# A change to a kernel

A Trainium2 kernel in Tile for eight cores. Each change is traced through the code before it is run; then its result is given, and at the end why.

## The inputs

From the reference program:

~~~python
kernel_name = 'mk_prb_d1_jaxref_r8_a50ee6'
~~~

The reference program's inputs, by name, type and shape, before any split over the cores:

~~~text
L0_attn_x: bfloat16 [4, 512, 128]
L0_attn_ln1_g: bfloat16 [128]
L0_attn_ln1_b: bfloat16 [128]
L0_attn_ln2_g: bfloat16 [128]
L0_attn_ln2_b: bfloat16 [128]
L0_attn_W_qkv: bfloat16 [128, 384]
L0_attn_W_O: bfloat16 [128, 128]
L0_attn_b_O: bfloat16 [128]
L0_attn_W_ug: bfloat16 [128, 256]
L0_attn_b_ug: bfloat16 [256]
L0_attn_B_w: bfloat16 [128, 128]
L0_attn_A: bfloat16 [128]
L0_attn_C_w: bfloat16 [128, 128]
L0_attn_mlp_W1: bfloat16 [128, 512]
L0_attn_mlp_b1: bfloat16 [512]
L0_attn_mlp_W2: bfloat16 [512, 128]
L0_attn_mlp_b2: bfloat16 [128]
L0_ffn_router_ln_w: bfloat16 [128]
L0_ffn_router_ln_b: bfloat16 [128]
L0_ffn_router_w: bfloat16 [128, 8]
L0_ffn_router_b: bfloat16 [8]
L0_ffn_exp_ln_w: bfloat16 [8, 128]
L0_ffn_exp_ln_b: bfloat16 [8, 128]
L0_ffn_w1: bfloat16 [8, 128, 512]
L0_ffn_b1: bfloat16 [8, 512]
L0_ffn_w2: bfloat16 [8, 512, 128]
L0_ffn_b2: bfloat16 [8, 128]
L0_ffn_out_ln_w: bfloat16 [128]
L0_ffn_out_ln_b: bfloat16 [128]
~~~

## The kernel

This version passes the check below.

~~~python
import numpy as np
import ml_dtypes
import concourse.bass as bass
from concourse import mybir
A = mybir.ActivationFunctionType
ALU = mybir.AluOpType
AX = mybir.AxisListType
BF = mybir.dt.bfloat16
F32 = mybir.dt.float32
U32 = mybir.dt.uint32
ET = mybir.EngineType
EPS = 1e-5
NEG = -1.0e30
def input_shard_spec():
    return {"L0_attn_x": (("core_a", "core_b"), None, None)}
def _tables():
    c = np.arange(128)
    ident = np.eye(128, dtype=np.float32)
    qsel = (c[:, None] % 32 == c[None, :] % 32).astype(np.float32)
    hmask = ((c[:, None] // 8) % 4 == np.arange(4)[None, :]).astype(np.float32)
    iota = np.tile(np.arange(8, dtype=np.float32)[None, :], (128, 1))
    j = np.arange(512)
    sel = -(c[:, None] % 32 == 2 * (j[None, :] // 128) + (j[None, :] % 128) // 64).astype(np.float32)
    cst = np.concatenate([qsel, hmask, iota], axis=1)
    q = c[:, None] % 32
    kk = np.arange(64)[None, :]
    band = (kk > q) & (kk <= q + 32)
    m = np.where(band, 0.0, NEG).astype(np.float32)
    m0 = np.where(band & (kk >= 32), 0.0, NEG).astype(np.float32)
    dyn = np.zeros((2, 128, 1026), np.float32)
    for h in range(2):
        for b in range(8):
            dyn[h, :, b * 64:(b + 1) * 64] = m0 if (h == 0 and b == 0) else m
        dyn[h, :, 512] = float(h)
        dyn[h, 0:32, 514:1026] = dyn[h, 0:32, 0:512]
        dyn[h, 32:64, 514:1026] = sel[0:32]
    bf = ml_dtypes.bfloat16
    return ident.astype(bf), cst.astype(bf), dyn.astype(bf)
def kernel(tc, ins, outs):
    nc = tc.nc
    I = {k.replace("L0_", ""): v for k, v in ins.items()}
    out = outs[0]
    id_np, cst_np, dyn_np = _tables()
    id_d = nc.inline_tensor(id_np, name="id_tab")
    cst_d = nc.inline_tensor(cst_np, name="cst_tab")
    dyn_d = nc.inline_tensor(dyn_np, name="dyn_tab")
    PE, ACT, DVE, POOL, SP = nc.tensor, nc.scalar, nc.vector, nc.gpsimd, nc.sync
    with tc.sbuf_pool(name="sb", bufs=1) as sb, tc.psum_pool(name="ps", bufs=1) as ps, \
            tc.manual_schedule(engines={ET.PE, ET.Activation, ET.DVE, ET.Pool, ET.SP}):
        def T(shape, dt, name):
            return sb.tile(shape, dt, name=name)
        def bank(tag, bufs, shape=(128, 512), dt=F32, name=None):
            return ps.tile(list(shape), dt, tag=tag, bufs=bufs, name=name or tag)
        def vrow(k):
            return I[k].rearrange("(a d) -> a d", a=1)
        pid = SP.partition_id()
        half = pid % 2
        x0 = I["attn_x"][0]
        x_t = T([128, 4, 128], BF, "x_t")
        ident = T([128, 128], BF, "ident")
        rows1 = T([128, 128], BF, "rows1")
        rowsB = T([128, 128], BF, "rowsB")
        rowsC = T([128, 128], BF, "rowsC")
        b1r = T([128, 512], BF, "b1r")
        mb1r = T([128, 512], BF, "mb1r")
        epst = T([128, 6], F32, "epst")
        mx = [T([128, 32], BF, f"mx{g}") for g in range(4)]
        rq = [T([128, 128], BF, f"rq{g}") for g in range(4)]
        wide = T([128, 512], BF, "wide")
        cst = T([128, 140], BF, "cst")
        DVE.memset(wide[:], 0.0)
        DVE.memset(rows1[:], 0.0)
        DVE.memset(rowsB[:], 0.0)
        DVE.memset(epst[:, 0:1], EPS)
        DVE.memset(epst[:, 1:2], EPS * EPS)
        DVE.memset(epst[:, 2:4], -0.5)
        DVE.memset(epst[:, 4:5], float(np.log(2.0)))
        DVE.memset(rowsC[:], 0.0)
        DVE.memset(b1r[:], 0.0)
        DVE.memset(mb1r[:], 0.0)
        for g in range(4):
            DVE.memset(mx[g][:], 0.0)
        for g in range(4):
            DVE.memset(rq[g][:], 0.0)
        RB = dict(rlw=0, rlb=1, A=2, b_ug=3, ew=5, eb=13)
        RC = dict(ln2_g=0, ln2_b=1, b_O=2, mb2=3, rb=4)
        ACT.dma_start(out=x_t[:, 0:2, :], in_=x0[0:256, :].rearrange("(p a) d -> p a d", a=2))
        ACT.dma_start(out=ident[:], in_=id_d[:, :])
        ACT.dma_start(out=rows1[0:1, :], in_=vrow("attn_ln1_g"))
        ACT.preload_act_table_set("natural_log_exp_and_others")
        SP.dma_start(out=x_t[:, 2:4, :], in_=x0[bass.ds(half * 256, 256), :].rearrange("(p a) d -> p a d", a=2))
        SP.dma_start(out=rows1[1:2, :], in_=vrow("attn_ln1_b"))
        wqkv = T([128, 384], BF, "wqkv")
        SP.dma_start(out=wqkv[:], in_=I["attn_W_qkv"][:, :])
        SP.dma_start(out=cst[:], in_=cst_d[:, :])
        dyn = T([128, 1026], BF, "dyn")
        SP.dma_start(out=dyn[:], in_=dyn_d[bass.ds(half, 1), :, :].rearrange("a p f -> p (a f)"))
        POOL.dma_start(out=rowsB[0:1, :], in_=vrow("ffn_router_ln_w"))
        POOL.dma_start(out=rowsB[1:2, :], in_=vrow("ffn_router_ln_b"))
        POOL.dma_start(out=rowsB[5:13, :], in_=I["ffn_exp_ln_w"][:, :])
        POOL.dma_start(out=rowsB[13:21, :], in_=I["ffn_exp_ln_b"][:, :])
        POOL.dma_start(out=rowsB[2:3, :], in_=vrow("attn_A"))
        POOL.dma_start(out=rowsB[3:5, :], in_=I["attn_b_ug"].rearrange("(a d) -> a d", d=128))
        wug = T([128, 256], BF, "wug")
        SP.dma_start(out=wug[:], in_=I["attn_W_ug"][:, :])
        bw = T([128, 128], BF, "bw")
        SP.dma_start(out=bw[:], in_=I["attn_B_w"][:, :])
        rw_b = T([128, 8], BF, "rw_b")
        SP.dma_start(out=rw_b[:], in_=I["ffn_router_w"][:, :])
        SP.dma_start(out=b1r[0:8, :], in_=I["ffn_b1"][:, :])
        SP.dma_start(out=mb1r[0:1, :], in_=vrow("attn_mlp_b1"))
        w1 = T([128, 8, 512], BF, "w1")
        w2 = T([128, 8, 4, 128], BF, "w2")
        w1v = I["ffn_w1"].rearrange("e h i -> h e i")
        w2v = I["ffn_w2"].rearrange("e (p c) h -> p e c h", c=4)
        def ldw1(e):
            SP.dma_start(out=w1[:, e:e + 2, :], in_=w1v[:, e:e + 2, :])
        def ldw2(e):
            SP.dma_start(out=w2[:, e:e + 2], in_=w2v[:, e:e + 2])
        ldw1(0)
        SP.dma_start(out=rowsC[4:5, 0:8], in_=vrow("ffn_router_b"))
        wo = T([128, 128], BF, "wo")
        SP.dma_start(out=wo[:], in_=I["attn_W_O"][:, :])
        cwc = T([128, 2, 128], BF, "cwc")
        SP.dma_start(out=cwc[:, 0, :], in_=I["attn_C_w"][:, :])
        SP.dma_start(out=rowsC[2:3, :], in_=vrow("attn_b_O"))
        ldw1(2)
        SP.dma_start(out=rowsC[0:1, :], in_=vrow("attn_ln2_g"))
        SP.dma_start(out=rowsC[1:2, :], in_=vrow("attn_ln2_b"))
        ldw2(0)
        b2t = T([8, 128], BF, "b2t")
        SP.dma_start(out=b2t[:], in_=I["ffn_b2"][:, :])
        ldw1(4)
        mw1 = T([128, 512], BF, "mw1")
        SP.dma_start(out=mw1[:], in_=I["attn_mlp_W1"][:, :])
        ldw2(2)
        mw2 = T([128, 4, 128], BF, "mw2")
        SP.dma_start(out=mw2[:], in_=I["attn_mlp_W2"].rearrange("(p c) h -> p c h", c=4))
        ldw1(6)
        ldw2(4)
        ldw2(6)
        owb = T([128, 3, 128], BF, "owb")
        SP.dma_start(out=owb[:, 2, :], in_=vrow("attn_mlp_b2").to_broadcast([128, 128]))
        SP.dma_start(out=owb[:, 0, :], in_=vrow("ffn_out_ln_w").to_broadcast([128, 128]))
        SP.dma_start(out=owb[:, 1, :], in_=vrow("ffn_out_ln_b").to_broadcast([128, 128]))
        va = T([128, 4, 16, 2, 9], BF, "va")
        st = T([128, 4, 6], F32, "st")
        mv = T([128, 4, 2], F32, "mv")
        rA = T([128, 4], F32, "rA")
        r1 = T([128, 2], F32, "r1")
        xhf = T([128, 2, 128], F32, "xhf")
        xhb = T([128, 2, 128], BF, "xhb")
        identf = T([128, 128], F32, "identf")
        POOL.tensor_copy(identf[:], ident[:])
        POOL.memset(va[:], 0.0)
        cf = T([128, 12], F32, "cf")
        POOL.tensor_copy(cf[:], cst[:, 128:140])
        POOL.memset(va[0:64, :, :, 0, 8], 1.0)
        POOL.memset(va[64:128, :, :, 1, 8], 1.0)
        hmask, iota = cf[:, 0:4], cf[:, 4:12]
        qsel = cst[:, 0:128]
        wdr = T([128, 128], BF, "wdr")
        rwf = T([128, 8], F32, "rwf")
        flag = T([128, 1], F32, "flag")
        def stats(h):
            for t in (2 * h, 2 * h + 1):
                DVE.bn_stats(st[:, t, :], x_t[:, t, :])
            for t in (2 * h, 2 * h + 1):
                DVE.bn_aggr(mv[:, t, :], st[:, t, :])
            lnv = T([128, 2], F32, f"lnv{h}")
            ACT.activation(lnv[:], mv[:, 2 * h:2 * h + 2, 1], A.Ln, scale=1.0 + EPS, bias=epst[:, 1:2])
            ACT.activation(rA[:, 2 * h:2 * h + 2], lnv[:], A.Exp, scale=-0.5)
        stats(0)
        stats(1)
        for t in (1, 0):
            DVE.tensor_scalar(xhb[:, t, :], x_t[:, t, :], mv[:, t, 0:1], rA[:, t:t + 1], op0=ALU.subtract, op1=ALU.mult)
        Sg = [bank("a", 4, (128, 512), F32, f"S{g}") for g in range(4)]
        for _ in range(8):
            PE.matmul(Sg[3][:], wide[:, 0:128], wide[:], start=True, stop=True)
        lnv1 = T([128, 2], F32, "lnv1")
        ACT.activation(lnv1[:], mv[:, 2:4, 1], A.Ln, scale=1.0, bias=epst[:, 0:1])
        ACT.activation(r1[:], lnv1[:], A.Exp, scale=-0.5, bias=epst[:, 4:5])
        colp = bank("m", 1, (128, 128), BF, "colp")
        PE.transpose(colp[:], rows1[:], ident[:])
        cols1 = T([128, 2], F32, "cols1")
        xTp = bank("h", 3, (128, 2, 128), BF, "xTp")
        for t in (1, 0):
            PE.transpose(xTp[:, t, :], xhb[:, t, :], ident[:])
        xTo = bank("h", 3, (128, 2, 128), F32, "xTo")
        for t in range(2):
            DVE.tensor_scalar(xhf[:, t, :], x_t[:, 2 + t, :], mv[:, 2 + t, 0:1], rA[:, 2 + t:3 + t], op0=ALU.subtract, op1=ALU.mult)
            PE.transpose(xTo[:, t, :], xhf[:, t, :], identf[:])
            if t == 0:
                DVE.tensor_copy(cols1[:], colp[:, 0:2])
        colBp = bank("m", 1, (128, 128), BF, "colBp")
        PE.transpose(colBp[:], rowsB[:], ident[:])
        xa = T([128, 512], BF, "xa")
        nat = lambda ap: ap.rearrange("p (q a) -> p a q", a=2)
        ACT.activation(nat(xa[:, 0:256]), xTp[:], A.Identity, scale=cols1[:, 0:1], bias=cols1[:, 1:2])
        DVE.tensor_scalar(nat(xa[:, 256:512]), xTo[:], cols1[:, 0:1], cols1[:, 1:2], op0=ALU.mult, op1=ALU.add)
        cols = T([128, 21], F32, "cols")
        DVE.tensor_copy(cols[:], colBp[:, 0:21])
        xhT = T([128, 256], BF, "xhT")
        for _ in range(2):
            PE.matmul(Sg[3][:], wide[:, 0:128], wide[:], start=True, stop=True)
        for g in range(4):
            POOL.tensor_copy(rq[g][0:32, :], qsel[0:32, :])
        POOL.tensor_tensor(wdr[:], bw[:], wug[:, 0:128], op=ALU.add)
        POOL.tensor_copy(flag[:], dyn[:, 512:513])
        POOL.tensor_copy(rwf[:], rw_b[:])
        def dummy(t, n):
            o = t[:].rearrange("p a b -> p (a b)") if len(t.shape) == 3 else t[:]
            for _ in range(n):
                PE.matmul(o, wide[:, 0:128], wide[:], start=True, stop=True)
        def col(name, j=0):
            return cols[:, RB[name] + j:RB[name] + j + 1]
        ib = lambda r: ident[:, r:r + 1].to_broadcast([128, 128])
        qps = [bank(g, n, (128, 4, 32), F32, "qp" + g) for g, n in (("m", 1), ("h", 3))]
        for i in range(2):
            PE.matmul(qps[i][:].rearrange("p b q -> p (b q)"), wqkv[:, 0:128], xa[:, 256 + 128 * i:384 + 128 * i], start=True, stop=True)
        kp = bank("h", 3, (128, 288), F32, "kp")
        PE.matmul(kp[:], wqkv[:, 128:256], xa[:, 224:512], start=True, stop=True)
        xn2 = T([128, 2, 128], BF, "xn2")
        def xn2_op(t):
            DVE.tensor_scalar(xn2[:, t, :], x_t[:, 2 + t, :], mv[:, 2 + t, 0:1], r1[:, t:t + 1], op0=ALU.subtract, op1=ALU.mult)
        xn2_op(0)
        qeA = T([128, 4, 4, 32], BF, "qeA")
        qeB = T([128, 4, 4, 32], BF, "qeB")
        kT = T([128, 288], BF, "kT")
        for h4 in range(4):
            ACT.mul(qeA[:, :, h4, :], qps[0][:], hmask[:, h4:h4 + 1])
        DVE.tensor_tensor(qeB[:], qps[1][:].unsqueeze(2).to_broadcast([128, 4, 4, 32]), hmask.unsqueeze(1).unsqueeze(3).to_broadcast([128, 4, 4, 32]), op=ALU.mult)
        DVE.tensor_copy(kT[:], kp[:])
        def qe(gs, b):
            t = qeA if b < 4 else qeB
            return t[gs, b % 4, :, :].rearrange("p h q -> p (h q)")
        dummy(Sg[3], 3)
        for g in range(4):
            gs = slice(32 * g, 32 * g + 32)
            PE.matmul(Sg[g][:], qsel[gs, :], dyn[gs, 0:512], start=True, stop=False, tile_position=(32 * g, 0))
        xn2_op(1)
        for b in range(8):
            for g in range(4):
                gs = slice(32 * g, 32 * g + 32)
                PE.matmul(Sg[g][:, b * 64:(b + 1) * 64], qe(gs, b), kT[gs, b * 32:b * 32 + 64], start=False, stop=(b == 7), tile_position=(32 * g, 0))
        ACT.copy(xhT[:], xTo[:].rearrange("p a q -> p (a q)"))
        xr = T([128, 256], F32, "xr")
        ACT.activation(xr[:], xTo[:].rearrange("p a q -> p (a q)"), A.Identity, scale=col("rlw"), bias=col("rlb"))
        vp = bank("h", 3, (128, 4, 128), F32, "vp")
        for b in range(8):
            c0 = (b % 2) * 64
            PE.matmul(vp[c0:c0 + 64, b // 2, :], xa[:, 224 + 32 * b:288 + 32 * b], wqkv[:, 256:384], start=True, stop=True, tile_position=(0, c0))
        b1p = bank("h", 3, (128, 4, 9), F32, "b1p")
        for c in range(4):
            PE.matmul(b1p[:, c, 0:8], b1r[:, c::4], ident[:, 0:8], start=True, stop=True)
            PE.matmul(b1p[:, c, 8:9], mb1r[:, c::4], ident[:, 0:1], start=True, stop=True)
        b1c = T([128, 4, 9], F32, "b1c")
        def va_copy(i, copy):
            rs = slice(64 * i, 64 * i + 64)
            copy(va[rs, :, :, i, 0:8], vp[rs, :, :].rearrange("p b (h d) -> p b h d", d=8))
        xes, hes = {}, {}
        def prep(e):
            xe = sb.tile([128, 256], BF, tag="xe", bufs=8, name=f"xe{e}")
            POOL.tensor_scalar(xe[:], xhT[:], col("ew", e), col("eb", e), op0=ALU.mult, op1=ALU.add)
            hes[e] = sb.tile([128, 4, 256], BF, tag="he", bufs=8, name=f"he{e}")
            xes[e] = xe
        hps = {}
        def on_act(e, j):
            return (2 * e + j) % 8 in (1, 3, 4, 5, 6, 7)
        def up_pe(e, j, hp=None):
            if hp is None:
                hp = bank("h", 3, (128, 2, 256), F32, "hp")
            hps[e, j] = hp
            oa = on_act(e, j)
            for c in range(2):
                cc = 2 * j + c
                if not oa:
                    PE.matmul(hp[:, c, :], b1r[:, cc::4], ident[:, e:e + 1].to_broadcast([128, 256]), start=True, stop=False)
                PE.matmul(hp[:, c, :], w1[:, e, cc::4], xes[e][:], start=oa, stop=True)
        def up_act(e, j):
            hp = hps[e, j]
            if on_act(e, j):
                for c in range(2):
                    cc = 2 * j + c
                    ACT.activation(hes[e][:, cc, :], hp[:, c, :], A.Gelu, bias=b1c[:, cc, e:e + 1])
            else:
                ACT.activation(hes[e][:, 2 * j:2 * j + 2, :], hp[:], A.Gelu)
        def up(e, j):
            up_pe(e, j)
            up_act(e, j)
        pT = T([128, 4, 4, 128], BF, "pT")
        Tg, mxps = [], []
        def st_a(g):
            mxp = bank("m", 1, (128, 128), F32, f"mxp{g}")
            PE.matmul(mxp[32:64, :], mx[g][:], ident[:], start=True, stop=True, tile_position=(0, 32))
            ACT.copy(rq[g][32:64, :], mxp[32:64, :])
        def st_blk(g):
            gs = slice(32 * g, 32 * g + 32)
            Tg.append(bank("a", 4, (128, 4, 128), F32, f"ST{g}"))
            for b in range(8):
                c0 = (b % 2) * 64
                PE.matmul(Tg[g][c0:c0 + 64, b // 2, :], kT[gs, b * 32:b * 32 + 64], qe(gs, b), start=(b < 2), stop=False, tile_position=(32 * g, c0))
        def st_b_pe(g):
            for p in range(4):
                PE.matmul(Tg[g][:, p, :], dyn[:, 514 + p * 128:642 + p * 128], rq[g][:], start=False, stop=(p == 3))
        def st_b_act(g):
            ACT.activation(pT[:, g, :, :], Tg[g][:], A.Exp, scale=float(8 ** -0.5))
        ovs = []
        def pv(g):
            if not ovs:
                ovs.append(bank("a", 4, (128, 16, 2, 9), F32, "ov"))
            for h4 in range(4):
                for p in range(4):
                    h = 4 * g + h4
                    PE.matmul(ovs[0][32 * p:32 * p + 32, h], pT[:, g, p, h4 * 32:h4 * 32 + 32], va[:, p, h], start=True, stop=True, tile_position=(0, 32 * p))
        dp = bank("h", 3, (128, 512), F32, "dp")
        PE.matmul(dp[:], wdr[:], xa[:], start=True, stop=False)
        PE.matmul(dp[:], rowsB[:], ident[:, RB["b_ug"]:RB["b_ug"] + 1].to_broadcast([128, 512]), start=False, stop=True)
        for g in range(4):
            DVE.tensor_reduce(mx[g][:, 0:8], Sg[g][:].rearrange("p (b k) -> p b k", k=64), axis=AX.X, op=ALU.max)
            if g == 0:
                DVE.tensor_copy(b1c[:], b1p[:])
        va_copy(0, DVE.tensor_copy)
        va_copy(1, DVE.tensor_copy)
        colC = T([128, 2], F32, "colC")
        prep(0)
        POOL.tensor_scalar(cwc[:, 1, :], cwc[:, 0, :], -1.0, None, op0=ALU.mult)
        for e in range(1, 8):
            prep(e)
        st_a(0)
        st_blk(0)
        st_a(1)
        st_b_pe(0)
        st_b_act(0)
        gp = bank("h", 3, (128, 2, 128), F32, "gp")
        for t in range(2):
            PE.matmul(gp[:, t, :], xa[:, 256 + t:512:2], wug[:, 128:256], start=True, stop=False)
            PE.matmul(gp[:, t, :], ib(RB["b_ug"] + 1), rowsB[:], start=False, stop=True)
        st_blk(1)
        st_a(2)
        st_b_pe(1)
        st_b_act(1)
        st_blk(2)
        st_a(3)
        st_b_pe(2)
        st_b_act(2)
        st_blk(3)
        st_b_pe(3)
        st_b_act(3)
        ACT.preload_act_table_set("gelu_and_others")
        colCp = bank("m", 1, (128, 128), BF, "colCp")
        PE.transpose(colCp[:], rowsC[:], ident[:])
        sT0 = T([128, 256], F32, "sT0")
        s0 = T([128, 1], F32, "s0")
        sT = T([128, 256], BF, "sT")
        DVE.tensor_tensor_scan(sT0[:], col("A").to_broadcast([128, 256]), dp[:, 0:256], 0.0, op0=ALU.mult, op1=ALU.add)
        DVE.tensor_scalar(s0[:], sT0[:, 255:256], flag[:], None, op0=ALU.mult)
        DVE.tensor_tensor_scan(sT[:], col("A").to_broadcast([128, 256]), dp[:, 256:512], s0[:], op0=ALU.mult, op1=ALU.add)
        pv(0)
        pv(1)
        up_pe(0, 0)
        pv(2)
        th = T([128, 2, 128], F32, "th")
        ACT.activation(th[:], gp[:], A.Tanh, scale=0.5)
        up_act(0, 0)
        pm = [bank("a", 4, (128, 2, 128), F32, f"pm{t}") for t in range(2)]
        for t in range(2):
            PE.matmul(pm[t][:].rearrange("p a d -> p (a d)"), sT[:, t::2], cwc[:].rearrange("p a d -> p (a d)"), start=True, stop=False)
            PE.matmul(pm[t][:], ib(RC["b_O"]), rowsC[:].unsqueeze(1).to_broadcast([128, 2, 128]), start=False, stop=False)
            PE.matmul(pm[t][:, 0, :], ident[:], xn2[:, t, :], start=False, stop=False)
        pv(3)
        lp = bank("h", 3, (128, 2, 8), F32, "lp")
        PE.matmul(lp[:], ib(RC["rb"]), rowsC[:, 0:8].unsqueeze(1).to_broadcast([128, 2, 8]), start=True, stop=False)
        for t in range(2):
            PE.matmul(lp[:, t, :], xr[:, t * 128:(t + 1) * 128], rwf[:], start=False, stop=(t == 1))
        up_pe(0, 1)
        up_act(0, 1)
        ov = ovs[0]
        rec = T([128, 16, 2], F32, "rec")
        DVE.reciprocal(rec[:], ov[:, :, :, 8])
        ob = T([128, 2, 128], BF, "ob")
        tg = T([128, 2], F32, "tg")
        DVE.tensor_copy(colC[:], colCp[:, 0:2])
        oTp = bank("m", 1, (128, 256), BF, "oTp")
        for t in range(2):
            DVE.tensor_tensor(ob[:, t, :].rearrange("p (h d) -> p h d", d=8), ov[:, :, t, 0:8], rec[:, :, t].unsqueeze(2).to_broadcast([128, 16, 8]), op=ALU.mult)
            PE.transpose(oTp[:, t * 128:(t + 1) * 128], ob[:, t, :], ident[:])
        lg = T([128, 2, 8], F32, "lg")
        m8 = T([128, 2, 8], F32, "m8")
        i8 = T([128, 2, 8], U32, "i8")
        DVE.tensor_copy(lg[:], lp[:])
        oT = T([128, 256], BF, "oT")
        DVE.tensor_copy(oT[:].rearrange("p (c b q) -> p b c q", b=2, q=32), oTp[:].rearrange("p (b c q) -> p b c q", b=2, q=32))
        for t in range(2):
            DVE.max(m8[:, t, :], lg[:, t, :])
        for u in range(2):
            DVE.max_index(i8[:, u, :], m8[:, u, :], lg[:, u, :])
        dm = T([128, 2], F32, "dm")
        DVE.tensor_tensor(dm[:], m8[:, :, 0], m8[:, :, 1], op=ALU.subtract)
        ACT.activation(tg[:], dm[:], A.Tanh, scale=0.5)
        idf = T([128, 2, 2], F32, "idf")
        DVE.tensor_copy(idf[:], i8[:, :, 0:2])
        gw = T([128, 2, 2], F32, "gw")
        oh = T([128, 2, 2, 8], F32, "oh")
        gate = T([128, 2, 8], F32, "gate")
        DVE.tensor_tensor(oh[:], iota.unsqueeze(1).unsqueeze(1).to_broadcast([128, 2, 2, 8]), idf[:].unsqueeze(3).to_broadcast([128, 2, 2, 8]), op=ALU.is_equal)
        def gates():
            DVE.tensor_scalar(gw[:, :, 0], tg[:], 0.5, 0.5, op0=ALU.mult, op1=ALU.add)
            DVE.tensor_scalar(gw[:, :, 1], tg[:], -0.5, 0.5, op0=ALU.mult, op1=ALU.add)
            DVE.tensor_tensor(oh[:], oh[:], gw[:].unsqueeze(3).to_broadcast([128, 2, 2, 8]), op=ALU.mult)
            DVE.tensor_tensor(gate[:], oh[:, :, 0, :], oh[:, :, 1, :], op=ALU.add)
        for t in range(2):
            PE.matmul(pm[t][:], oT[:, t::2], wo[:].unsqueeze(1).to_broadcast([128, 2, 128]), start=False, stop=True)
        up(1, 0)
        x1 = T([128, 2, 128], F32, "x1")
        st2 = T([128, 2, 6], F32, "st2")
        mv2 = T([128, 2, 2], F32, "mv2")
        rr2 = T([128, 2], F32, "rr2")
        for t in range(2):
            DVE.tensor_tensor(x1[:, t, :], pm[t][:, 1, :], th[:, t, :], op=ALU.mult)
        for t in range(2):
            DVE.tensor_tensor(x1[:, t, :], pm[t][:, 0, :], x1[:, t, :], op=ALU.add)
        for t in range(2):
            DVE.bn_stats(st2[:, t, :], x1[:, t, :])
        for t in range(2):
            DVE.bn_aggr(mv2[:, t, :], st2[:, t, :])
        DVE.tensor_scalar(rr2[:], mv2[:, :, 1], 4.0 * EPS, None, op0=ALU.add)
        POOL.tensor_tensor(rr2[:], rr2[:], epst[:, 2:4], op=ALU.pow)
        gates()
        gateb = T([128, 2, 8], BF, "gateb")
        POOL.tensor_copy(gateb[:], gate[:])
        acc = T([128, 2, 128], F32, "acc")
        def down(e):
            eo = [bank("a", 4, (128, 128), F32, f"eo{t}") for t in range(2)]
            for c in range(4):
                for t in range(2):
                    PE.matmul(eo[t][:], hes[e][:, c, t * 128:(t + 1) * 128], w2[:, e, c, :], start=(c == 0), stop=(c == 3))
            for t in range(2):
                if e == 0:
                    DVE.tensor_scalar(acc[:, t, :], eo[t][:], gate[:, t, e:e + 1], None, op0=ALU.mult)
                else:
                    DVE.scalar_tensor_tensor(acc[:, t, :], eo[t][:], gate[:, t, e:e + 1], acc[:, t, :], op0=ALU.mult, op1=ALU.add)
        up(1, 1)
        up(2, 0)
        up(2, 1)
        up(3, 0)
        down(0)
        up(3, 1)
        down(1)
        hb = T([128, 2, 128], BF, "hb")
        hTp = bank("m", 1, (128, 256), BF, "hTp")
        for t in range(2):
            DVE.tensor_scalar(hb[:, t, :], x1[:, t, :], mv2[:, t, 0:1], rr2[:, t:t + 1], op0=ALU.subtract, op1=ALU.mult)
            PE.transpose(hTp[:, t * 128:(t + 1) * 128], hb[:, t, :], ident[:])
        hT = T([128, 256], BF, "hT")
        DVE.tensor_scalar(hT[:], hTp[:], colC[:, 0:1], colC[:, 1:2], op0=ALU.mult, op1=ALU.add)
        up(4, 0)
        up(4, 1)
        down(2)
        gTp = bank("m", 1, (8, 256), BF, "gTp")
        for t in range(2):
            PE.transpose(gTp[:, t * 128:(t + 1) * 128], gateb[:, t, :], ident[:])
        gT = T([8, 256], BF, "gT")
        DVE.tensor_copy(gT[:], gTp[:])
        mh = T([128, 4, 256], BF, "mh")
        def mlp_up(j):
            hp = bank("h", 3, (128, 2, 256), F32, "mhp")
            for c in range(2):
                PE.matmul(hp[:, c, :], mw1[:, 2 * j + c::4], hT[:], start=True, stop=True)
            for c in range(2):
                ACT.activation(mh[:, 2 * j + c, :], hp[:, c, :], A.Gelu, bias=b1c[:, 2 * j + c, 8:9])
        mlp_up(0)
        mlp_up(1)
        down(3)
        bp = bank("m", 1, (128, 2, 128), F32, "bp")
        for t in range(2):
            PE.matmul(bp[:, t, :], gT[:, t * 128:(t + 1) * 128], b2t[:], start=True, stop=True)
        DVE.tensor_tensor(acc[:], acc[:], bp[:], op=ALU.add)
        up(5, 0)
        up(5, 1)
        down(4)
        mo = bank("m", 1, (128, 2, 128), F32, "mo")
        for t in range(2):
            for c in range(4):
                PE.matmul(mo[:, t, :], mh[:, c, t * 128:(t + 1) * 128], mw2[:, c, :], start=(c == 0), stop=(c == 3))
        xx1 = T([128, 2, 128], F32, "xx1")
        s3 = T([128, 2, 128], F32, "s3")
        xob = T([128, 2, 128], F32, "xob")
        obf = owb[:, 1, :].unsqueeze(1).to_broadcast([128, 2, 128])
        POOL.tensor_tensor(xob[:], x_t[:, 2:4, :], obf, op=ALU.add)
        POOL.tensor_tensor(xob[:], xob[:], owb[:, 2, :].unsqueeze(1).to_broadcast([128, 2, 128]), op=ALU.add)
        DVE.scalar_tensor_tensor(xx1[:], x1[:], 0.5, xob[:], op0=ALU.mult, op1=ALU.add)
        up(6, 0)
        up(6, 1)
        down(5)
        up(7, 0)
        up(7, 1)
        DVE.tensor_tensor(s3[:], mo[:], xx1[:], op=ALU.add)
        down(6)
        down(7)
        st3 = T([128, 2, 6], F32, "st3")
        mv3 = T([128, 2, 2], F32, "mv3")
        rr3 = T([128, 2], F32, "rr3")
        f = T([128, 2, 128], F32, "f")
        fin = T([128, 2, 128], BF, "fin")
        for t in range(2):
            DVE.bn_stats(st3[:, t, :], acc[:, t, :])
        for t in range(2):
            DVE.bn_aggr(mv3[:, t, :], st3[:, t, :])
        DVE.tensor_scalar(rr3[:], mv3[:, :, 1], EPS, None, op0=ALU.add)
        POOL.tensor_tensor(rr3[:], rr3[:], epst[:, 2:4], op=ALU.pow)
        for t in range(2):
            DVE.scalar_tensor_tensor(f[:, t, :], acc[:, t, :], mv3[:, t, 0:1], owb[:, 0, :], op0=ALU.subtract, op1=ALU.mult)
        for t in range(2):
            DVE.scalar_tensor_tensor(fin[:, t, :], f[:, t, :], rr3[:, t:t + 1], s3[:, t, :], op0=ALU.mult, op1=ALU.add)
        every = T([128, 8, 256], BF, "every")
        with tc.collective(replica_groups=[list(range(8))], shared_outs=[every[:]], sems=1) as cc:
            (recv,) = cc.sems
            inc = cc.remote_dma_broadcast_einops(every[:], fin[:].rearrange("p a d -> p (a d)"), remote_sem=recv, repeat="R p f -> S p R f")
            cc.wait_inc(recv, inc, acquire=[every[:]])
        ov_ = out.rearrange("b (h p a) d -> p (b h) (a d)", h=2, a=2)
        SP.dma_start(out=ov_[:, 0:4], in_=every[:, 0:4])
        ACT.dma_start(out=ov_[:, 4:8], in_=every[:, 4:8])
~~~

## The check

Each version is built for the chip and then run in the instruction-level simulator with its race detector on. The run must end, and the outputs must be finite and agree with the reference within bounds. A version can fail by a data race, a semaphore race, a deadlock, NaN or inf, wrong values, a read of memory that it has not written, or a refusal by the build. The simulator fills memory that was never written with NaN and refuses most reads of bytes that still belong to an earlier tile. Tile gives a tile its slot at its first write; tiles of one tag take their slots in the order in which the code first writes them, while other ready work may be reordered; a deadlock over slots is found when the kernel is built.

## Change 1, to the kernel above

~~~diff
--- before.py
+++ after.py
@@ -2,6 +2,7 @@
 import ml_dtypes
 import concourse.bass as bass
 from concourse import mybir
+from concourse.libnrt import CoreAddress, get_dma_mask_from_physical, logical_to_physical_core_id
 A = mybir.ActivationFunctionType
 ALU = mybir.AluOpType
 AX = mybir.AxisListType
@@ -513,11 +514,21 @@
             DVE.scalar_tensor_tensor(f[:, t, :], acc[:, t, :], mv3[:, t, 0:1], owb[:, 0, :], op0=ALU.subtract, op1=ALU.mult)
         for t in range(2):
             DVE.scalar_tensor_tensor(fin[:, t, :], f[:, t, :], rr3[:, t:t + 1], s3[:, t, :], op0=ALU.mult, op1=ALU.add)
+        finf = fin[:].rearrange("p a d -> p (a d)")
         every = T([128, 8, 256], BF, "every")
         with tc.collective(replica_groups=[list(range(8))], shared_outs=[every[:]], sems=1) as cc:
             (recv,) = cc.sems
-            inc = cc.remote_dma_broadcast_einops(every[:], fin[:].rearrange("p a d -> p (a d)"), remote_sem=recv, repeat="R p f -> S p R f")
-            cc.wait_inc(recv, inc, acquire=[every[:]])
+            for arm in tc.SwitchCoreId([ET.Pool], n=128):
+                base, r = arm.logical - arm.logical % 8, arm.logical % 8
+                phys = [logical_to_physical_core_id(base + k, arm.node_id_4) for k in range(8)]
+                masks = [get_dma_mask_from_physical(phys[k], phys[0]) for k in range(8)]
+                if r:
+                    to = CoreAddress.from_physical(phys[0])
+                    cc.remote_dma(every[:, r, :], finf, remote_sem=recv, pid=to.pnc, routing_id=to.rid, dma_engine_mask=masks[r])
+                else:
+                    cc.wait_entry_barrier(synchronizes=[every[:]])
+                    cc.wait_inc(recv, sum(bin(m).count("1") for m in masks[1:]), acquire=[every[:]])
         ov_ = out.rearrange("b (h p a) d -> p (b h) (a d)", h=2, a=2)
-        SP.dma_start(out=ov_[:, 0:4], in_=every[:, 0:4])
+        SP.dma_start(out=ov_[:, 0], in_=finf)
+        SP.dma_start(out=ov_[:, 1:4], in_=every[:, 1:4])
         ACT.dma_start(out=ov_[:, 4:8], in_=every[:, 4:8])
~~~

### Trace

1. The hunks in order.
 - The import adds `CoreAddress`, `get_dma_mask_from_physical` and `logical_to_physical_core_id`.
 - `finf` names the [128, 256] BF view of `fin`.
 - The broadcast and its unconditional `wait_inc` become a `SwitchCoreId` on Pool. Arms with r≠0 issue one `remote_dma` into core 0's `every[:, r, :]`; arms with r=0 wait on the entry barrier and on `recv`.
 - The first SP output DMA splits into `ov_[:, 0]` from `finf` and `ov_[:, 1:4]` from `every[:, 1:4]`. The ACT DMA for slots 4 to 7 is unchanged.
 - No PSUM bank or pool tag changes. `every` and `recv` keep their names.

2. Names. `finf = fin[:].rearrange("p a d -> p (a d)")` is a view and takes no slot. Its bytes come from the two `scalar_tensor_tensor` writes into `fin[:, t, :]`, t=0 and t=1, both on DVE. The remote DMA on Pool and the SP store both read `fin` after those writes as traced in the code, so Tile has a dependency for each. The view is fully written on every core.

3. Shapes. `every[:, r, :]` is [128, 256] BF, which equals `finf`: 512 bytes per partition. `ov_` is [p, 8, 256], so `ov_[:, 0]` is [128, 256] and matches `finf`, while `ov_[:, 1:4]` is [128, 3, 256] and matches `every[:, 1:4]`. All transfers are plain BF to BF, so there is no cast, and SP and ACT may issue them. The three output DMAs cover slots 0, 1–3 and 4–7 without overlap. No shape fault is found.

4. Arms by hand, logical cores 0 to 7, base 0.
 - Core 0: r=0, no send, waits.
 - Core 1: r=1, sends to `phys[0]` at `every[:, 1, :]` with `masks[1]`.
 - Core 4: r=4, sends to slot 4 with `masks[4]`.
 - Core 7: r=7, sends to slot 7 with `masks[7]`.
 - Core 8, if there were one, would have base 8; with `n=128` the arms merely cover more ids than these eight.
 
 Each arm's destination slot is distinct, so the seven remote writes do not overlap.

5. Is the semaphore count met on core 0? The wait is for `sum(bin(m).count("1") for m in masks[1:])`, one per engine bit in each of the seven senders' masks. Each sender passes the same `masks[r]`, computed by the same expression. If a remote DMA adds one per engine in its mask, the total equals the wait exactly, and reaching it requires all seven to finish. The printed lines do not show the increment that `remote_dma` makes, and the Trainium skill does not say it for this call. The sum is a complete total rather than a partial threshold, so no subset of senders could meet it under that rule. No ambiguous wait is visible.

6. Can a sender write before core 0 is ready? Core 0 calls `cc.wait_entry_barrier(synchronizes=[every[:]])`. The sender arms show no explicit barrier call. Whether `remote_dma` includes it lies inside the builder and is not shown. `every` has its own name in a pool of `bufs=1`, so no earlier tile's live bytes share a named slot with it, and nothing on core 0 writes or reads it before the wait. An early arrival would therefore not destroy data. Core 0's read of slots 1–7 follows `acquire=[every[:]]`. That side closes.

7. Who writes `every` on cores 1 to 7? In the old code the broadcast put every core's `fin` into every core's `every`, all eight slots. In the new code every send is addressed to `CoreAddress.from_physical(phys[0])`. On core 1 the only transfer naming `every` before the stores is the source-side `remote_dma`, whose destination lies on core 0. No memset touches `every`. So on core 1 all eight slots remain unwritten, and the same holds on cores 4 and 7.

8. Are the stores restricted to core 0? `SP.dma_start(out=ov_[:, 0], in_=finf)`, `SP.dma_start(out=ov_[:, 1:4], in_=every[:, 1:4])` and `ACT.dma_start(out=ov_[:, 4:8], in_=every[:, 4:8])` stand outside the `SwitchCoreId` loop, at the outer indentation. Every core runs them. On cores 1–7 the second and third read 7 × 512 bytes per partition that nothing wrote; the simulator's fill makes these NaN, and they go straight into `out`.

9. Slot 0 on those cores. `ov_[:, 0]` takes the local `finf`. On core 0 that is rank 0's block, which is right. On core 3 it is rank 3's block stored at rank 0's place, which is finite and wrong. Both effects leave only core 0 with a right `out`.

10. Could the per-core `out` of cores 1–7 be ignored? The printed program declares only an input shard spec; the previous version filled the whole `out` on each core. Which core's copy is compared is not printed. If only core 0's copy counts and the DMA of NaN is tolerated, the version gets through, since core 0's data is complete. The check text says that the outputs must be finite, without exempting any core.

11. Neighbours. Pool's preceding work is the `pow` into `rr3`; the switch follows it on that queue. On core 0 SP can store `finf` ahead of the receive, because it does not read `every`. ACT and SP wait on Pool's acquire through Tile. Nothing forms a cycle: core 0 waits on senders, and senders wait at most for the cores' entry signals, which do not depend on `recv`.

12. Weighing. Core 0's gather appears sound. The certain event on every schedule is that cores 1–7 read never-written slots of `every` and store NaN in `out`; the wrong slot 0 comes beside it. The same bytes could be reported as an unwritten read, but the fill makes NaN in the output the likeliest first symptom. The forecast is failure by NaN, with real uncertainty over whether only core 0's copy is compared.

Verdict before the run: it produces NaN or inf (chance of passing: 36 in 100).

### Result

The version read memory that it had not written, or went out of bounds.

~~~text
concourse.bass_interp.WorkerFailure: Worker process crashed during simulation: 2 (exit code 1), 3 (exit code 1), 4 (exit code 1), 5 (exit code 1), 6 (exit code 1), 8 (exit code 1)
Worker 2 raised RuntimeError: Attempt to read data for sbuf tensor every_838 (id: 114) accessed memory that's uninitialized
(The other workers' errors are in this exception's `raised`, and on stderr.)
~~~

## Trying a fix

Steps 7 and 8 found this. `every_838` (id 114) is the tile `every`; worker 2, the one quoted, reads it unwritten in a store outside the switch. Workers 3 to 6 and 8 also died. Only the gathering core may store, so all three stores need a branch.

~~~diff
--- before.py
+++ after.py
@@ -530,5 +530,7 @@
                     cc.wait_inc(recv, sum(bin(m).count("1") for m in masks[1:]), acquire=[every[:]])
         ov_ = out.rearrange("b (h p a) d -> p (b h) (a d)", h=2, a=2)
-        SP.dma_start(out=ov_[:, 0], in_=finf)
-        SP.dma_start(out=ov_[:, 1:4], in_=every[:, 1:4])
-        ACT.dma_start(out=ov_[:, 4:8], in_=every[:, 4:8])
+        for arm in tc.SwitchCoreId([ET.SP, ET.Activation], n=128):
+            if arm.logical % 8 == 0:
+                SP.dma_start(out=ov_[:, 0], in_=finf)
+                SP.dma_start(out=ov_[:, 1:4], in_=every[:, 1:4])
+                ACT.dma_start(out=ov_[:, 4:8], in_=every[:, 4:8])
~~~

Cores 1 to 7 no longer read `every`, and core 0 reads slots 1 to 7 after the announced count. The count, tiles and remote writes stay. The new risks are a switch over two queues with empty arms, and above all a comparison of every core's `out`, which cores 1 to 7 now leave unwritten. That second question makes the outcome nearly even. Chance of passing: 50 in 100.

The patched version passed the check.

The run confirms that the two reads of `every` on cores 1 to 7 were the fault and that the check accepts an `out` left unwritten there (not run on a chip). The patch cures it, and the gather stays on core 0. "all three stores need a branch" is too strong: the first reads `finf`, which every core writes; leaving that store outside the branch was not tried. Cores 1 to 7 now give up their stores.

## Why change 1 failed

The deciding rule is that a store may read only bytes of a tile in its core's own memory that have been written for that tile, by the core itself or by a peer; it comes from the check's text and the message. Before the change the broadcast protected the stores: it filled all eight slots of `every` on every core, so stores common to all cores were safe.

A chip copies whatever bytes lie there; core 0's gather is untouched by the fault, so only the checker objects as far as the compared result shows (chip not run).

The trace in hindsight. The cause was found, but the symptom forecast was wrong: the simulator refused the read. Steps 7 and 8 decided it.

Step 8, "the simulator's fill makes these NaN, and they go straight into `out`", is false: the read raised an error. Step 12, "failure by NaN", falls with it, though it named the unwritten read as the alternative. Step 11, "ACT and SP wait on Pool's acquire", is false: `cc.wait_inc` executes nothing on Pool; the later reads of `every` wait for the count. For the same reason step 1 is wrong that the arms with r=0 wait on `recv`.

Step 9's wrong slot 0 is gone in the patched version, since cores 1 to 7 store nothing there. It passes with their `out` unwritten, so they are evidently not held to the reference, which settles step 10's doubt. That pass also shows the count of step 5, which rested on an unseen increment, being met in the simulator.

To carry over. When a broadcast becomes a gather to one core, check every later read of the receive buffer that still runs on all cores, and name who writes those bytes on each sender. Expect this simulator to refuse the unwritten read before any NaN reaches an output.
